# A change to a kernel

A Trainium2 kernel in raw Bass. Each change is traced through the code before it is run; then its result is given, and at the end why.

## The inputs

From the reference program:

~~~python
kernel_name = 'mk_adaln_ffn_d1_seqx_r2_e0f863'
~~~

The reference program's inputs, by name, type and shape:

~~~text
x: float32 [16, 512, 512]
itok_B_0_2: int32 [16]
L0_cond_W1: float32 [512, 128]
L0_cond_b1: float32 [128]
L0_cond_v: float32 [128]
L0_ffn_ln_gamma: float32 [512]
L0_ffn_ln_beta: float32 [512]
L0_ffn_fc1_q: int32 [512, 2048]
L0_ffn_fc1_scales: float32 [4, 2048]
L0_ffn_fc1_bias: float32 [2048]
L0_ffn_fc2_q: int32 [2048, 512]
L0_ffn_fc2_scales: float32 [16, 512]
L0_ffn_fc2_bias: float32 [512]
~~~

## The kernel

This version passes the check below. Parts that the changes do not touch are left out, as marked.

~~~python
from contextlib import ExitStack
import concourse.bass as bass
from concourse import mybir
ALU = mybir.AluOpType
ACT = mybir.ActivationFunctionType
AX_X = mybir.AxisListType.X
F32 = mybir.dt.float32
F32R = mybir.dt.float32r
I32 = mybir.dt.int32
P = 128
Q = 32
NEG = -1e30
EPS = 1e-5
def build(nc, x, itok, cond_w, cond_b, cond_v, gamma, beta, fc1_q, fc1_s, fc1_b, fc2_q, fc2_s, fc2_b, out):
    B, S, D = x.shape
    F = fc1_q.shape[1]
    NJ = S // P
    ND = D // P
    NF = F // P
    NG = NF // ND
# ... lines 21 to 27 stand in the diff
            return ctx.enter_context(nc.sbuf_tensor(name, shape, dt))
        def sem(name):
            return ctx.enter_context(nc.semaphore(name))
        with ExitStack() as raw:
            q1, s1, q2, s2 = (raw.enter_context(nc.sbuf_tensor(name, shape, dt)) for name, shape, dt in (
                ("fc1_codes", [P, ND, F], I32), ("fc1_scaled", [P, ND, F], F32),
                ("fc2_codes", [P, NF, D], I32), ("fc2_scaled", [P, NF, D], F32)))
        w1_hi = sb("w1_hi", [P, ND, F], F32R)
        w1_lo = sb("w1_lo", [P, ND, F], F32R)
        w2_hi = sb("w2_hi", [P, NF, D], F32R)
        w2_lo = sb("w2_lo", [P, NF, D], F32R)
        wc_hi = sb("wc_hi", [P, ND, P], F32R)
        wc_lo = sb("wc_lo", [P, ND, P], F32R)
        hT_hi = sb("hT_hi", [P, ND, S], F32R)
        hT_lo = sb("hT_lo", [P, ND, S], F32R)
        xt = [sb(f"x{p}", [P, NJ, D]) for p in range(2)]
        scratch = sb("scratch", [P, NJ * SLOT])
        xs_hi = [sb(f"xs_hi{i}", [P, D], F32R) for i in range(2)]
        xs_lo = [sb(f"xs_lo{i}", [P, D], F32R) for i in range(2)]
        with ExitStack() as shared:
            h_f = [shared.enter_context(nc.sbuf_tensor(f"h_f{i}", [P, S], F32)) for i in range(2)]
        part_hi = sb("part_hi", [P, S], F32R)
        part_lo = sb("part_lo", [P, S], F32R)
        coef = sb("coef", [P, S], F32R)
        u_rows = sb("u_rows", [P, D], F32R)
        u_sums = sb("u_sums", [P, Q])
        e_all = sb("e_all", [P, NJ, Q])
        y_f = [sb(f"y_f{i}", [P, S]) for i in range(2)]
        y_hi = [sb(f"y_hi{i}", [P, S], F32R) for i in range(2)]
        y_lo = [sb(f"y_lo{i}", [P, S], F32R) for i in range(2)]
        b2h = sb("b2h", [P, D])
        ident = sb("ident", [P, P])
        v_bc = sb("v_bc", [P, P])
        sgn = sb("sgn", [P, P])
        ident_q = sb("ident_q", [P, Q])
        row_kind = sb("row_kind", [P, 4])
        sgn_blk = sb("sgn_blk", [P, NJ])
        pen_sel = sb("pen_sel", [P, NJ])
        pen_own = sb("pen_own", [P, NJ])
        ones = sb("ones", [P, Q])
        b1c = sb("b1c", [P, 1])
        v_col = sb("v_col", [P, 1])
        gam = sb("gam", [P, ND])
        bet = sb("bet", [P, ND])
        b1 = sb("b1", [P, NF])
        tok_i = sb("tok_i", [P, B], I32)
        tok = sb("tok", [P, B])
        is0 = sb("is0", [P, B])
        is1 = sb("is1", [P, B])
# ... lines 77 to 82 stand in the diff
        par = sb("par", [P, B, 8])
        cur = sb("cur", [P, 8])
        pen_p = sb("pen_p", [P, P])
        columns4 = sb("columns4", [P, 12 * NJ])
        taken = iter(range(12))
        def small():
            k = next(taken)
            return columns4[:, k * NJ:(k + 1) * NJ]
        pen_c = small()
        blk_max = small()
        s_col = small()
# ... lines 94 to 96 left out
        dcnt = small()
        c_row = small()
        stats = sb("stats", [P, NJ, 6])
        mv = sb("mv", [P, NJ, 2])
        ve = small()
        nt = small()
        rs_i = small()
        rstd = [small() for _ in range(2)]
        th = scratch[:, 0:S]
        sc_row = scratch[:, SLOT:SLOT + S]
        fwd = scratch[:, 2 * SLOT:2 * SLOT + S + 1]
# ... lines 108 to 115 stand in the diff
            return ap.rearrange("p (j n) -> p j n", j=NJ)
        def f32(ap):
            return ap.bitcast(F32)
        def bank(name):
            return ctx.enter_context(nc.psum_tensor(name, [P, 512], F32))
# ... lines 121 to 127 stand in the diff
        x_in = [[sem(f"x_in{p}_{J}") for J in range(NJ)] for p in range(2)]
        stored = [sem(f"stored{J}") for J in range(NJ)]
        pool_const = sem("pool_const")
        dve_const = sem("dve_const")
# ... lines 132 to 138 stand in the diff
        xt_ready = sem("xt_ready")
        at_done = sem("at_done")
        tanh_done = sem("tanh_done")
        sc_mm = sem("sc_mm")
        sc_ready = sem("sc_ready")
        args_ready = sem("args_ready")
        exp_done = sem("exp_done")
        pc_ready = sem("pc_ready")
        xs_ready = sem("xs_ready")
        xs_used = sem("xs_used")
        usum_done = sem("usum_done")
# ... lines 150 to 159 left out
        h_ready = sem("h_ready")
# ... lines 161 to 169 left out
        final_done = sem("final_done")
        last_rows = sem("last_rows")
        LAST = 2 * NF - 4
        PE_PLAN = {3: [("T", 0)], 4: [("AT", 0), ("T", 1)], 5: [("AT", 1), ("T", 2)], 6: [("AT", 2), ("T", 3)],
                   7: [("AT", 3)], 8: [("SC", 0)], 14: [("USUM", 0), ("U", 0)], 16: [("DSUM", 0)],
                   18: [("PZ", 0)], 19: [("PZ", 1)], 20: [("PZ", 2)], 21: [("PZ", 3)]}
        ACT_PLAN = {3: [("XT", 0)], 4: [("XT", 1)], 5: [("XT", 2)], 6: [("XT", 3)], 7: [("TANH", 0)],
                    8: [("SC", 0)], 12: [("EXP", 0)], 14: [("U", 0)], 18: [("PZ", 0)], 19: [("PZ", 1)],
                    20: [("PZ", 2)], 21: [("PZ", 3)]}
        DVE_PLAN = {3: [("XT", 0)], 4: [("XT", 1)], 5: [("XT", 2)], 6: [("XT", 3)], 7: [("PAR", 0)],
                    8: [("SCAN", 0)], 9: [("COLS", 0)], 10: [("ROWMAX", 0)], 11: [("ARGS", 0)], 12: [("XS", 0)],
# ... lines 181 to 199 stand in the diff
            return isinstance(b, int) and b == B - 1
# ... lines 201 to 223 stand in the diff
            x_dram = x.rearrange("b (j p) d -> (b j) p d", p=P)
            out_dram = out.rearrange("b (j p) d -> (b j) p d", p=P)
            def load_x(a, p):
                for J in range(NJ):
                    sp.dma_start(xt[p][:, J, :], x_dram[bass.ds(a * NJ + J, 1), :, :].rearrange("a p d -> p (a d)")).then_inc(x_in[p][J], 16)
# ... lines 229 to 251 stand in the diff
                for J in range(NJ):
                    sp.wait_ge(stored[J], b * 16)
                    sp.dma_start(xt[p][:, J, :], x_dram[bass.ds((b + 1) * NJ + J, 1), :, :].rearrange("a p d -> p (a d)")).then_inc(x_in[p][J], 16)
            with sp.Fori(0, B // 2 - 1) as i:
                turn(i * 2 + 1, 0)
                turn(i * 2 + 2, 1)
            for b in (B - 2, B - 1):
                for J in range(NJ):
                    store(b, b % 2, J)
            for J in range(NJ):
                sp.wait_ge(stored[J], 16 * B)
        @block.gpsimd
        def _(pool):
            done = [0]
            def link(ins):
# ... lines 267 to 310 stand in the diff
                stage_a(i * 2 + 2, 0)
# ... lines 312 to 328 stand in the diff
                act.wait_ge(sc_mm, a + 1)
                copy(sc_row, a_ps[0][:]).then_inc(sc_ready, 1)
            def exps(a, _):
                act.wait_ge(args_ready, a + 1)
                nc.scalar.activation(e_all[:, :, 0:3], e_arg[:].rearrange("p (j o) -> p j o", o=1).to_broadcast([P, NJ, 3]),
                                     ACT.Exp).then_inc(exp_done, 1)
                nc.scalar.activation(c_f, c_f, ACT.Exp, bias=m_col[:, 0:1]).then_inc(exp_done, 1)
                for J in range(NJ):
                    blk = p_f[:, J * P:(J + 1) * P]
                    nc.scalar.activation(blk, blk, ACT.Exp, bias=s_col[:, J:J + 1]).then_inc(exp_done, 1)
            def u_hi_part(a, _):
                act.wait_ge(u_done, a + 1)
                copy(u_rows[:], a_ps[0][:]).then_inc(u_hi, 1)
            def pool_rows(a, J):
                if J == 0:
                    act.wait_ge(c_ready, a + 1)
                act.wait_ge(pz_done, a * NJ + (J + 1))
                nc.scalar.activation(pooled[J], a_ps[J % 2][:], ACT.Copy, scale=c_row[:, J:J + 1]).then_inc(pooled_done, 1)
            def h_scaled(a, c):
                act.wait_ge(h_tr, a * ND + (c + 1))
                if c >= 2:
                    act.wait_ge(hT_done, a * ND + (c - 1))
                nc.scalar.activation(h_f[c % 2][:], a_ps[c % 2][:], ACT.Identity, bias=bet[:, c:c + 1],
                                     scale=gam[:, c:c + 1]).then_inc(h_affine, 1)
            steps = {"XT": xt_hi_part, "TANH": tanh, "SC": scores, "EXP": exps, "U": u_hi_part, "PZ": pool_rows}
            def silu(b, k):
                act.wait_ge(fc1_done, b * NF + (k + 1))
# ... lines 356 to 365 stand in the diff
                nc.scalar.activation(hi, wf, ACT.Copy, scale=1.0 if g < ND else 0.5).then_inc(w_unit[g], 1)
# ... lines 367 to 379 stand in the diff
                            steps[name](b + 1, n)
                if with_a:
# ... lines 382 to 391 stand in the diff
            for c in range(ND):
                h_scaled(0, c)
            ffn(0, True, True)
            ffn(1, True)
            with act.Fori(1, B // 2 - 1) as i:
                ffn(i * 2, True)
                ffn(i * 2 + 1, True)
            ffn(B - 2, True)
            ffn(B - 1, False)
        @block.vector
        def _(dve):
            v = nc.vector
            done = [0]
            def link(ins):
                done[0] += 1
                ins.then_inc(dve_const, 1)
# ... lines 408 to 444 stand in the diff
                def count(self, ins):
                    self.n += 1
                    ins.then_inc(dve_step, 1)
                def wait(self):
                    dve.wait_ge(dve_step, self.base + self.n)
                def __call__(self, ins):
                    self.count(ins)
                    self.wait()
# ... lines 453 to 462 stand in the diff
                v.tensor_tensor(lo, xt[p][:, n, :], f32(hi), ALU.subtract).then_inc(xs_ready, 1)
            def params(a, _, p, ch):
                flat = par[:].rearrange("p b k -> p (b k)")
                ch(v.tensor_copy(cur[:], flat[:, bass.ds(a * 8, 8)]))
                ch(v.tensor_scalar(pen_p[:], sgn[:], cur[:, 0:1], NEG, ALU.is_equal, ALU.mult))
                ch(v.tensor_scalar(pen_c[:], sgn_blk[:], cur[:, 0:1], NEG, ALU.is_equal, ALU.mult))
                ch(v.tensor_tensor(pen_c[:], pen_c[:], pen_own[:], ALU.min))
            def scans(a, _, p, ch):
                dve.wait_ge(sc_ready, a + 1)
                ch(v.memset(fwd[:, 0:1], NEG))
                ch(v.memset(bwd[:, S:S + 1], NEG))
                ch(v.tensor_tensor_scan(fwd[:, 1:S + 1], sc_row, sc_row, NEG, ALU.max, ALU.max))
                ch(v.tensor_tensor_scan(bwd[:, 0:S][:, ::-1], sc_row[:, ::-1], sc_row[:, ::-1], NEG, ALU.max, ALU.max))
            def columns(a, _, p, ch):
                ch(v.tensor_reduce(blk_max[:], by_block(sc_row), AX_X, ALU.max))
                ch(v.tensor_tensor(by_block(th), by_block(sc_row), ident[:].rearrange("p (o n) -> p o n", o=1).to_broadcast([P, NJ, P]), ALU.mult))
                ch(v.tensor_reduce(s_col[:], by_block(th), AX_X, ALU.add))
                ch(v.tensor_tensor(e_arg[:], s_col[:], blk_max[:], ALU.subtract))
                ch(v.tensor_tensor(m_sel[:], blk_max[:], pen_sel[:], ALU.add))
                ch(v.tensor_reduce(m_col[:], m_sel[:], AX_X, ALU.max))
            def row_max(a, _, p, ch):
                ch(v.tensor_tensor(th, fwd[:, 0:S], bwd[:, 1:S + 1], ALU.max))
                ch(v.tensor_scalar(sc_row, fwd[:, 1:S + 1], cur[:, 1:2], None, ALU.add))
                ch(v.scalar_tensor_tensor(sc_row, bwd[:, 0:S], cur[:, 2:3], sc_row, ALU.add, ALU.max))
                ch(v.scalar_tensor_tensor(sc_row, th, cur[:, 3:4], sc_row, ALU.add, ALU.max))
            def exp_args(a, _, p, ch):
                ch(v.tensor_tensor(by_block(p_f), pen_p[:].rearrange("p (o n) -> p o n", o=1).to_broadcast([P, NJ, P]), by_block(sc_row), ALU.subtract))
                v.tensor_tensor(by_block(c_f), pen_c[:].rearrange("p (n o) -> p n o", o=1).to_broadcast([P, NJ, P]), by_block(sc_row),
                                ALU.subtract).then_inc(args_ready, 1)
            def split_pc(a, _, p, ch):
                dve.wait_ge(exp_done, a * 6 + 6)
                ch(v.tensor_copy(part_hi[:], p_f))
                ch(v.tensor_tensor(part_lo[:], p_f, f32(part_hi[:]), ALU.subtract))
                ch(v.tensor_copy(coef[:], c_f))
                v.scalar_tensor_tensor(coef[:], f32(coef[:]), row_kind[:, 1:2], c_f, ALU.mult, ALU.add).then_inc(pc_ready, 1)
            def move_usum(a, _, p, ch):
                dve.wait_ge(usum_done, a + 1)
                v.tensor_scalar(u_sums[:], a_ps[1][:, 0:1].to_broadcast([P, Q]), row_kind[:, 3:4], None, ALU.mult).then_inc(usum_ready, 1)
            def row_scale(a, _, p, ch):
                dve.wait_ge(dsum_done, a + 1)
                ch(v.tensor_tensor(by_block(th[:, 0:P]), by_block(a_ps[1][:, 0:P]),
                                   ident_q[:].rearrange("p (o n) -> p o n", o=1).to_broadcast([P, NJ, Q]), ALU.mult))
                ch(v.tensor_reduce(dcnt[:], by_block(th[:, 0:P]), AX_X, ALU.add))
                ch(v.tensor_tensor(dcnt[:], dcnt[:], cur[:, 4:4 + NJ], ALU.mult))
                v.reciprocal(c_row[:], dcnt[:]).then_inc(c_ready, 1)
            def split_u(a, _, p, ch):
                dve.wait_ge(u_hi, a + 1)
                v.scalar_tensor_tensor(u_rows[:], f32(u_rows[:]), row_kind[:, 2:3], a_ps[0][:], ALU.mult, ALU.add).then_inc(u_ready, 1)
# ... lines 511 to 513 left out
            def row_rstd(a, _, p, ch):
# ... lines 515 to 518 left out
                ch(v.tensor_tensor(ve[:], mv[:, :, 1], ve[:], ALU.add))
                ch(v.tensor_scalar(rs_i[:].bitcast(I32), ve[:].bitcast(I32), 1, None, ALU.logical_shift_right))
                ch(v.tensor_scalar(rstd[0][:].bitcast(I32), rs_i[:].bitcast(I32), -1.0, float(0x5f3759df), ALU.mult, ALU.add))
                for n in range(3):
                    y, new = rstd[n % 2], rstd[(n + 1) % 2]
                    ch(v.tensor_tensor(nt[:], y[:], y[:], ALU.mult))
                    ch(v.scalar_tensor_tensor(nt[:], nt[:], -0.5, ve[:], ALU.mult, ALU.mult))
                    ch(v.scalar_tensor_tensor(new[:], nt[:], 1.5, y[:], ALU.add, ALU.mult))
            def normalise(a, _, p, ch):
                for J in range(NJ):
                    dve.wait_ge(res_added, a * NJ + (J + 1))
                    v.tensor_scalar(pooled[J], pooled[J], mv[:, J, 0:1], rstd[1][:, J:J + 1], ALU.subtract,
                                    ALU.mult).then_inc(h_ready, 1)
            def split_h(a, c):
                dve.wait_ge(h_affine, a * ND + (c + 1))
                if c == 0 and not is_first(a):
                    dve.wait_ge(fc1_done, a * NF)
                f = h_f[c % 2][:]
                v.tensor_copy(hT_hi[:, c, :], f).then_inc(hT_hi_done, 1)
                dve.wait_ge(hT_hi_done, a * ND + (c + 1))
                v.tensor_tensor(hT_lo[:, c, :], f, f32(hT_hi[:, c, :]), ALU.subtract).then_inc(hT_done, 1)
            steps = {"XT": xt_lo_part, "PAR": params, "SCAN": scans, "COLS": columns, "ROWMAX": row_max,
                     "ARGS": exp_args, "PC": split_pc, "USUM": move_usum, "DSUM": row_scale,
                     "XS": split_x, "U": split_u, "LN": row_stats, "RSTD": row_rstd, "H": normalise}
            def dequantise(g):
# ... lines 544 to 549 stand in the diff
                    dve.wait_ge(fc2_done, b * NF + (k - 1))
                v.tensor_copy(y_hi[k % 2][:], y_f[k % 2][:]).then_inc(yhi_done, 1)
                dve.wait_ge(yhi_done, b * NF + (k + 1))
                v.tensor_tensor(y_lo[k % 2][:], y_f[k % 2][:], f32(y_hi[k % 2][:]), ALU.subtract).then_inc(split_done, 1)
            def finish(b, p):
                if not is_last(b):
                    dve.wait_ge(fc2_done, b * NF + NF)
                for r in range(NJ):
                    if is_last(b):
                        dve.wait_ge(last_rows, r + 1)
                    dve.wait_ge(bias_added, b * NJ + (r + 1))
                    v.tensor_tensor(xt[p][:, r, :], z_ps[r][:], xt[p][:, r, :], ALU.add).then_inc(final_done, 1)
# ... lines 562 to 569 stand in the diff
                    if first:
                        for name, g in DVE_LATE.get(h, []):
# ... lines 572 to 578 stand in the diff
                if with_a:
                    assert ch.n == A_STEPS, ch.n
                    for c in range(ND):
                        split_h(b + 1, c)
# ... lines 583 to 593 stand in the diff
            ffn(0, 0, True, True)
            ffn(1, 1, True)
            with dve.Fori(1, B // 2 - 1) as i:
                ffn(i * 2, 0, True)
                ffn(i * 2 + 1, 1, True)
            ffn(B - 2, 0, True)
            ffn(B - 1, 1, False)
        @block.tensor
        def _(pe):
            mm = nc.tensor.matmul
            def transpose_x(a, s, p):
# ... lines 605 to 627 stand in the diff
            def u_sum(a, _, p):
                pe.wait_ge(exp_done, a * 6 + 1)
                for L in range(NJ):
                    rows, place = quadrant(L)
                    last = mm(a_ps[0][rows, :], e_all[:, L, :], xt[p][:, L, :], start=True, stop=True, **place)
                last.then_inc(u_done, 1)
            def e_sums(a, _, p):
                pe.wait_ge(exp_done, a * 6 + 1)
                for L in range(NJ):
                    rows, place = quadrant(L)
                    last = mm(a_ps[1][rows, 0:2], e_all[:, L, :], ones[:, 0:2], start=True, stop=True, **place)
                last.then_inc(usum_done, 1)
            def p_sums(a, _, p):
                pe.wait_ge(exp_done, a * 6 + 6)
                pe.wait_ge(usum_ready, a + 1)
                for n, (left, right) in enumerate(((ones, p_f), (u_sums, c_f))):
                    for q in range(P // Q):
                        rows, place = quadrant(q)
                        last = mm(by_block(a_ps[1][rows, 0:P]), left[:], by_block(right)[:, :, rows],
                                  start=(n == 0), stop=(n == 1), **place)
                last.then_inc(dsum_done, 1)
            def pool_block(a, J, p):
                o, cols = a_ps[J % 2][:], slice(J * P, (J + 1) * P)
# ... lines 651 to 653 left out
                elif J == 1:
# ... lines 655 to 658 left out
                hi, lo = xs_buffers(a, J)
                mm(o, part_hi[:, cols], hi, start=True, stop=False)
                mm(o, part_hi[:, cols], lo, start=False, stop=False)
                mm(o, part_lo[:, cols], hi, start=False, stop=False).then_inc(xs_used, 1)
                mm(o, coef[:, cols], u_rows[:], start=False, stop=True).then_inc(pz_done, 1)
            def transpose_h(a, c):
                if c == 0:
                    pe.wait_ge(h_ready, a * NJ + NJ)
                if c >= 2:
                    pe.wait_ge(h_affine, a * ND + (c - 1))
                for J in range(NJ):
                    last = nc.tensor.transpose(a_ps[c % 2][:, J * P:(J + 1) * P], pooled[J][:, c * P:(c + 1) * P], ident[:])
                last.then_inc(h_tr, 1)
            steps = {"T": transpose_x, "AT": project, "SC": scores, "U": u_sum, "USUM": e_sums, "DSUM": p_sums,
                     "PZ": pool_block}
# ... lines 674 to 685 stand in the diff
                last.then_inc(fc1_done, 1)
            def fc2(b, k):
                if is_first(b) and k % NG == 0:
                    pe.wait_ge(w_unit[ND + k // NG], 3)
                pe.wait_ge(split_done, b * NF + (k + 1))
                if k == 0 and not is_first(b):
                    pe.wait_ge(final_done, b * NJ)
                for r in range(NJ):
                    rows = slice(r * P, (r + 1) * P)
                    mm(z_ps[r][:], y_hi[k % 2][:, rows], w2_hi[:, k, :], start=(k == 0), stop=False)
                    mm(z_ps[r][:], y_hi[k % 2][:, rows], w2_lo[:, k, :], start=False, stop=False)
                    last = mm(z_ps[r][:], y_lo[k % 2][:, rows], w2_hi[:, k, :], start=False, stop=(k == NF - 1))
                    if is_last(b) and k == NF - 1:
                        last.then_inc(last_rows, 1)
                if not (is_last(b) and k == NF - 1):
                    last.then_inc(fc2_done, 1)
            def ffn(b, p, with_a):
                for h in range(LAST):
# ... lines 704 to 707 left out
                    if with_a:
                        for name, n in PE_PLAN.get(h, []):
                            steps[name](b + 1, n, 1 - p)
                if with_a:
                    transpose_h(b + 1, 0)
                    transpose_h(b + 1, 1)
                fc2(b, NF - 2)
                if with_a:
                    transpose_h(b + 1, 2)
                    transpose_h(b + 1, 3)
                fc2(b, NF - 1)
# ... lines 719 to 725 stand in the diff
                transpose_h(0, c)
            fc1(0, 0)
            fc1(0, 1)
            ffn(0, 0, True)
            ffn(1, 1, True)
            with pe.Fori(1, B // 2 - 1) as i:
                ffn(i * 2, 0, True)
                ffn(i * 2 + 1, 1, True)
            ffn(B - 2, 0, True)
            ffn(B - 1, 1, False)
# ... lines 736 to 738 left out
def kernel(**inputs):
# ... lines 740 to 745 left out
    for name in _INS:
        a = _np.ascontiguousarray(inputs[name])
        arrays[f"in_{name}_dram"] = a
        args.append(nc.dram_tensor(f"in_{name}_dram", a.shape, _mybir.dt.from_np(a.dtype), kind="ExternalInput").ap())
    shape = arrays["in_x_dram"].shape
    args.append(nc.dram_tensor("out_0_dram", shape, _mybir.dt.float32, kind="ExternalOutput").ap())
# ... lines 752 to 754 left out
~~~

## The check

Each version is built for the chip and then run in the instruction-level simulator with its race detector on. The run must end, and the outputs must be finite and agree with the reference within bounds. A version can fail by a data race, a semaphore race, a deadlock, NaN or inf, wrong values, a read of memory that it has not written, or a refusal by the build. The simulator fills memory that was never written with NaN and refuses most reads of bytes that still belong to an earlier tile.

## Change 1, to the kernel above

~~~diff
--- before.py
+++ after.py
@@ -21,7 +21,7 @@
     assert tuple(cond_w.shape) == (D, P)
     assert S == 512 and D == 512 and NJ == 4 and ND == 4 and NF == 16 and B % 2 == 0
     SLOT = 514
-    POOL_CONSTS = 15
+    POOL_CONSTS = 7
     A_STEPS = 50
     with ExitStack() as ctx:
         def sb(name, shape, dt=F32):
@@ -77,6 +77,8 @@
         row_i = sb("row_i", [P, NJ], I32)
         blk_i = sb("blk_i", [P, NJ], I32)
         blk_d = sb("blk_d", [P, NJ])
+        part_i = sb("part_i", [P, 2], I32)
+        part_f = sb("part_f", [P, 2])
         row_f = sb("row_f", [P, NJ])
         row_a = sb("row_a", [P, NJ])
         row_b = sb("row_b", [P, NJ])
@@ -108,8 +110,6 @@
         bwd = scratch[:, 3 * SLOT:3 * SLOT + S + 1]
         p_f = scratch[:, 2 * SLOT:2 * SLOT + S]
         c_f = scratch[:, 3 * SLOT:3 * SLOT + S]
-        kinds = scratch[:, 0:4 * P].rearrange("p (k n) -> p k n", k=4)
-        kinds_d = scratch[:, 2 * SLOT:2 * SLOT + 4 * P].rearrange("p (k n) -> p k n", k=4)
         pooled = [scratch[:, J * SLOT:J * SLOT + D] for J in range(NJ)]
         wc_f = scratch[:, SLOT:SLOT + ND * P]
         def by_block(ap):
@@ -121,7 +121,9 @@
         z_ps = [bank(f"z_ps{r}") for r in range(NJ)]
         y_ps = [bank(f"y_ps{i}") for i in range(2)]
         a_ps = [bank(f"a_ps{i}") for i in range(2)]
+        wc_in = sem("wc_in")
         cond_in = sem("cond_in")
+        v_ready = sem("v_ready")
         const_in = sem("const_in")
         tok_in = sem("tok_in")
         bias_in = sem("bias_in")
@@ -132,7 +134,6 @@
         dve_step = sem("dve_step")
         cond_ready = sem("cond_ready")
         w_in = [sem(f"w_in{g}") for g in range(2 * ND)]
-        codes_f = sem("codes_f")
         w_unit = [sem(f"w_unit{g}") for g in range(2 * ND)]
         xt_tr = sem("xt_tr")
         xt_hi = sem("xt_hi")
@@ -181,19 +182,17 @@
                     13: [("PC", 0)], 14: [("USUM", 0)], 15: [("U", 0), ("XS", 1)], 16: [("DSUM", 0)],
                     18: [("LN", 0), ("XS", 2)], 19: [("LN", 1), ("XS", 3)], 20: [("LN", 2)], 21: [("LN", 3)],
                     22: [("RSTD", 0)], 23: [("H", 0)]}
-        PE_FIRST = [("T", 0), ("T", 1), ("AT", 0), ("T", 2), ("AT", 1), ("T", 3), ("AT", 2), ("AT", 3), ("SC", 0),
-                    ("USUM", 0), ("U", 0), ("DSUM", 0),
+        PE_FIRST = [("AT", 0), ("AT", 1), ("AT", 2), ("AT", 3), ("SC", 0), ("USUM", 0), ("U", 0), ("DSUM", 0),
                     ("PZ", 0), ("PZ", 1), ("PZ", 2), ("PZ", 3)]
-        ACT_FIRST = [("XT", 0), ("XT", 1), ("XT", 2), ("XT", 3), ("TANH", 0), ("C", 0), ("SC", 0), ("C", 1), ("H", 0),
-                     ("C", 2), ("EXP", 0), ("H", 1), ("U", 0), ("C", 3), ("H", 2), ("PZ", 0), ("PZ", 1),
-                     ("PZ", 2), ("PZ", 3), ("H", 3), ("C", 4)]
-        DVE_FIRST = [("XT", 0), ("XT", 1), ("KINDS", 0), ("XT", 2), ("XT", 3), ("PAR", 0), ("XS", 0),
-                     ("SCAN", 0), ("COLS", 0), ("ROWMAX", 0), ("ARGS", 0), ("XS", 1), ("USUM", 0), ("PC", 0),
-                     ("U", 0), ("XS", 2), ("XS", 3), ("DSUM", 0), ("L", 0), ("L", 1), ("LN", 0), ("LN", 1), ("LN", 2), ("LN", 3),
-                     ("RSTD", 0), ("H", 0), ("L", 2)]
-        POOL_FIRST = [0, 1, 2, 3]
-        DVE_LATE = {0: [("D", 5)], 1: [("D", 6)], 2: [("L", 5)], 7: [("L", 6)], 13: [("D", 7)], 20: [("L", 7)]}
-        ACT_LATE = {0: [("H", 5)], 2: [("H", 6)], 15: [("H", 7)]}
+        ACT_FIRST = [("XT", 0), ("XT", 1), ("XT", 2), ("XT", 3), ("TANH", 0), ("SC", 0), ("W", 0), ("EXP", 0), ("U", 0),
+                     ("PZ", 0), ("PZ", 1), ("PZ", 2), ("W", ND), ("PZ", 3)]
+        DVE_FIRST = [("XT", 0), ("XT", 1), ("XT", 2), ("XT", 3), ("PAR", 0), ("D", 0), ("SCAN", 0), ("COLS", 0),
+                     ("ROWMAX", 0), ("ARGS", 0), ("XS", 0), ("XS", 1), ("USUM", 0), ("PC", 0), ("U", 0), ("DSUM", 0),
+                     ("XS", 2), ("XS", 3), ("L", 0), ("LN", 0), ("D", ND), ("LN", 1), ("LN", 2), ("LN", 3),
+                     ("RSTD", 0), ("H", 0), ("L", ND)]
+        DVE_LATE = {0: [("D", 1)], 1: [("D", 5)], 2: [("L", 1)], 3: [("D", 2), ("L", 5)], 4: [("D", 6)], 5: [("L", 2)],
+                    6: [("L", 6)], 15: [("D", 3)], 16: [("D", 7)], 17: [("L", 3)], 19: [("L", 7)]}
+        ACT_LATE = {1: [1], 2: [5], 4: [2], 5: [6], 16: [3], 17: [7]}
         def is_first(a):
             return isinstance(a, int) and a == 0
         def is_last(b):
@@ -201,23 +200,15 @@
         def xs_buffers(a, n):
             return (hT_hi[:, n, :], hT_lo[:, n, :]) if is_first(a) else (xs_hi[n % 2][:], xs_lo[n % 2][:])
         def xt_buffers(a, s):
-            if is_first(a) and s % 2:
-                return y_ps[0], y_hi[0], y_lo[0]
-            return a_ps[0], part_hi, part_lo
-        def xt_behind(a):
-            return 2 if is_first(a) else 1
+            if is_first(a):
+                return z_ps[s][:], hT_hi[:, s, :], hT_lo[:, s, :]
+            return a_ps[0][:], part_hi[:], part_lo[:]
         def w_views(g):
+            part = slice((g % ND) * NG, (g % ND + 1) * NG)
             if g < ND:
-                return q1[:, g, :], s1[:, g, :], w1_hi[:, g, :], w1_lo[:, g, :]
-            rows = slice((g - ND) * NG, (g - ND + 1) * NG)
-            return tuple(t[:, rows, :].rearrange("p k d -> p (k d)") for t in (q2, s2, w2_hi, w2_lo))
-        def w_lo_part(engine, e, g):
-            _, wf, hi, lo = w_views(g)
-            e.wait_ge(w_unit[g], 2)
-            if g < ND:
-                engine.tensor_tensor(lo, wf, f32(hi), ALU.subtract).then_inc(w_unit[g], 1)
-            else:
-                engine.scalar_tensor_tensor(lo, wf, 0.5, f32(hi), ALU.mult, ALU.subtract).then_inc(w_unit[g], 1)
+                cols = slice(part.start * P, part.stop * P)
+                return tuple(t[:, :, cols] for t in (q1, s1, w1_hi, w1_lo))
+            return tuple(t[:, part, :] for t in (q2, s2, w2_hi, w2_lo))
         block = ctx.enter_context(nc.Block())
         @block.sync
         def _(sp):
@@ -229,23 +220,27 @@
             def store(b, p, J):
                 sp.wait_ge(final_done, b * NJ + (J + 1))
                 sp.dma_start(out_dram[bass.ds(b * NJ + J, 1), :, :].rearrange("a p d -> p (a d)"), xt[p][:, J, :]).then_inc(stored[J], 16)
-            sp.dma_start(tok_i[:], itok.rearrange("(o d) -> o d", o=1).to_broadcast([P, B])).then_inc(tok_in, 16)
-            sp.dma_start(wc_f.rearrange("p (c a) -> p c a", c=ND), cond_w.rearrange("(c p) a -> p c a", p=P)).then_inc(cond_in, 16)
+            def load_w1(g):
+                cols = slice(g * NG * P, (g + 1) * NG * P)
+                sp.dma_start(q1[:, :, cols], fc1_q[:, cols].rearrange("(c p) f -> p c f", p=P)).then_inc(w_in[g], 16)
+                sp.dma_start(s1[:, :, cols], fc1_s[:, cols].rearrange("(o k) f -> o k f", o=1).to_broadcast([P, ND, NG * P])).then_inc(w_in[g], 16)
+            def load_w2(g):
+                rows = slice(g * NG, (g + 1) * NG)
+                sp.dma_start(q2[:, rows, :], fc2_q[g * NG * P:(g + 1) * NG * P, :].rearrange("(k p) d -> p k d", p=P)).then_inc(w_in[ND + g], 16)
+                sp.dma_start(s2[:, rows, :], fc2_s[rows, :].rearrange("(o k) d -> o k d", o=1).to_broadcast([P, NG, D])).then_inc(w_in[ND + g], 16)
             load_x(0, 0)
-            sp.dma_start(v_col[:], cond_v.rearrange("(p o) -> p o", o=1)).then_inc(cond_in, 16)
-            sp.dma_start(b1c[:], cond_b.rearrange("(p o) -> p o", o=1)).then_inc(cond_in, 16)
+            load_w1(0)
+            load_w2(0)
             sp.dma_start(gam[:], gamma.rearrange("(c p) -> p c", p=P), allow_slow_non_contiguous=True).then_inc(const_in, 16)
             sp.dma_start(bet[:], beta.rearrange("(c p) -> p c", p=P), allow_slow_non_contiguous=True).then_inc(const_in, 16)
             sp.dma_start(b1[:], fc1_b.rearrange("(c p) -> p c", p=P), allow_slow_non_contiguous=True).then_inc(const_in, 16)
             sp.dma_start(b2h[:], fc2_b.rearrange("(o d) -> o d", o=1).to_broadcast([P, D])).then_inc(bias_in, 16)
-            for c in range(ND):
-                sp.dma_start(q1[:, c, :], fc1_q[c * P:(c + 1) * P, :]).then_inc(w_in[c], 16)
-                sp.dma_start(s1[:, c, :], fc1_s[c:c + 1, :].to_broadcast([P, F])).then_inc(w_in[c], 16)
-            for g in range(ND):
-                rows = slice(g * NG, (g + 1) * NG)
-                sp.dma_start(q2[:, rows, :], fc2_q[g * NG * P:(g + 1) * NG * P, :].rearrange("(k p) d -> p k d", p=P)).then_inc(w_in[ND + g], 16)
-                sp.dma_start(s2[:, rows, :], fc2_s[rows, :].rearrange("(o k) d -> o k d", o=1).to_broadcast([P, NG, D])).then_inc(w_in[ND + g], 16)
+            load_w1(1)
+            load_w2(1)
             load_x(1, 1)
+            for g in range(2, ND):
+                load_w1(g)
+                load_w2(g)
             def turn(b, p):
                 for J in range(NJ):
                     store(b - 1, p, J)
@@ -267,44 +262,32 @@
                 done[0] += 1
                 ins.then_inc(pool_const, 1)
                 pool.wait_ge(pool_const, done[0])
+            link(nc.gpsimd.iota(row_i[:], pattern=[[P, NJ]], base=0, channel_multiplier=1))
+            link(nc.gpsimd.iota(blk_i[:], pattern=[[1, NJ]], base=0, channel_multiplier=0))
             link(nc.gpsimd.memset(ident[:], 0.0))
             link(nc.gpsimd.affine_select(out=ident[:], in_=ident[:], compare_op=ALU.not_equal, fill=1.0, base=0,
                                          pattern=[[-1, P]], channel_multiplier=1))
-            link(nc.gpsimd.iota(row_i[:], pattern=[[P, NJ]], base=0, channel_multiplier=1))
             link(nc.gpsimd.memset(sgn[:], 0.0))
             link(nc.gpsimd.affine_select(out=sgn[:], in_=sgn[:], compare_op=ALU.is_ge, fill=1.0, base=0,
                                          pattern=[[-1, P]], channel_multiplier=1))
             link(nc.gpsimd.affine_select(out=sgn[:], in_=sgn[:], compare_op=ALU.is_ge, fill=-1.0, base=0,
                                          pattern=[[1, P]], channel_multiplier=-1))
-            link(nc.gpsimd.iota(blk_i[:], pattern=[[1, NJ]], base=0, channel_multiplier=0))
-            link(nc.gpsimd.memset(kinds, 0.0))
-            for L in range(NJ):
-                link(nc.gpsimd.memset(kinds[:, 0, L * Q:(L + 1) * Q], float(L)))
-            for kind, row, value in ((1, 2, -1.0), (2, 1, -1.0), (3, 0, 1.0)):
-                link(nc.gpsimd.memset(kinds[:, kind, :].rearrange("p (q n) -> p q n", n=Q)[:, :, row:row + 1], value))
             assert done[0] == POOL_CONSTS
-            def scale_codes(g):
-                q, sc, _, _ = w_views(g)
-                pool.wait_ge(codes_f, g + 1)
-                nc.gpsimd.tensor_tensor(sc, q.bitcast(F32), sc, ALU.mult).then_inc(w_unit[g], 1)
             def residual(a, p, J):
                 pool.wait_ge(pooled_done, a * NJ + (J + 1))
                 nc.gpsimd.tensor_tensor(xt[p][:, J, :], xt[p][:, J, :], pooled[J], ALU.add).then_inc(res_added, 1)
             def bias(a, p, J):
                 pool.wait_ge(res_added, a * NJ + (J + 1))
+                if J == 0:
+                    pool.wait_ge(h_ready, a * NJ + NJ)
                 nc.gpsimd.tensor_tensor(xt[p][:, J, :], xt[p][:, J, :], b2h[:], ALU.add).then_inc(bias_added, 1)
             def stage_a(a, p):
                 for J in range(NJ):
                     residual(a, p, J)
-                if is_first(a):
-                    w_lo_part(nc.gpsimd, pool, 3)
-                    scale_codes(ND)
                 for J in range(NJ):
                     bias(a, p, J)
             pool.wait_ge(bias_in, 16)
             link(nc.gpsimd.tensor_scalar(b2h[:], b2h[:], 0.5, None, ALU.mult))
-            for g in POOL_FIRST:
-                scale_codes(g)
             stage_a(0, 0)
             with pool.Fori(0, B // 2 - 1) as i:
                 stage_a(i * 2 + 1, 1)
@@ -312,17 +295,21 @@
             stage_a(B - 1, 1)
         @block.scalar
         def _(act):
+            act.dma_start(wc_f.rearrange("p (c a) -> p c a", c=ND), cond_w.rearrange("(c p) a -> p c a", p=P)).then_inc(wc_in, 16)
+            act.dma_start(tok_i[:], itok.rearrange("(o d) -> o d", o=1).to_broadcast([P, B])).then_inc(tok_in, 16)
+            act.dma_start(v_col[:], cond_v.rearrange("(p o) -> p o", o=1)).then_inc(cond_in, 16)
+            act.dma_start(b1c[:], cond_b.rearrange("(p o) -> p o", o=1)).then_inc(cond_in, 16)
             def copy(o, i):
                 return nc.scalar.activation(o, i, ACT.Copy)
             def xt_hi_part(a, s):
                 act.wait_ge(xt_tr, a * NJ + (s + 1))
-                if s >= xt_behind(a):
-                    act.wait_ge(at_done, a * NJ + (s + 1 - xt_behind(a)))
+                if s >= 1 and not is_first(a):
+                    act.wait_ge(at_done, a * NJ + s)
                 bank, hi, _ = xt_buffers(a, s)
-                copy(hi[:], bank[:]).then_inc(xt_hi, 1)
+                copy(hi, bank).then_inc(xt_hi, 1)
             def tanh(a, _):
                 if is_first(a):
-                    act.wait_ge(cond_in, 16 * 3)
+                    act.wait_ge(cond_in, 16 * 2)
                 act.wait_ge(at_done, a * NJ + NJ)
                 nc.scalar.activation(th, a_ps[1][:], ACT.Tanh, bias=b1c[:, 0:1]).then_inc(tanh_done, 1)
             def scores(a, _):
@@ -356,10 +343,6 @@
                 if k >= 2 or not is_first(b):
                     act.wait_ge(split_done, b * NF + (k - 1))
                 nc.scalar.activation(y_f[k % 2][:], y_ps[k % 2][:], ACT.Silu, bias=b1[:, k:k + 1]).then_inc(silu_done, 1)
-            def float_codes(g):
-                q = w_views(g)[0]
-                act.wait_ge(w_in[g], 32)
-                nc.scalar.activation(q.bitcast(F32), q, ACT.Copy, bias=-128.0).then_inc(codes_f, 1)
             def w_hi_part(g):
                 _, wf, hi, _ = w_views(g)
                 act.wait_ge(w_unit[g], 1)
@@ -367,13 +350,11 @@
             def ffn(b, with_a, first=False):
                 for k in range(2):
                     silu(b, k)
-                    if first and k == 0:
-                        w_hi_part(ND)
                 for h in range(LAST):
                     if h % 2 == 0:
                         silu(b, h // 2 + 2)
                     if first:
-                        for _, g in ACT_LATE.get(h, []):
+                        for g in ACT_LATE.get(h, []):
                             w_hi_part(g)
                     if with_a:
                         for name, n in ACT_PLAN.get(h, []):
@@ -382,10 +363,8 @@
                     for c in range(ND):
                         h_scaled(b + 1, c)
             for name, n in ACT_FIRST:
-                if name == "H":
+                if name == "W":
                     w_hi_part(n)
-                elif name == "C":
-                    float_codes(n)
                 else:
                     steps[name](0, n)
             act.wait_ge(const_in, 16 * 3)
@@ -408,37 +387,41 @@
                 dve.wait_ge(dve_const, done[0])
             link(v.memset(e_all[:], 0.0))
             link(v.memset(ones[:], 1.0))
-            dve.wait_ge(tok_in, 16)
-            link(v.tensor_copy(tok[:], tok_i[:]))
-            link(v.tensor_scalar(is0[:], tok[:], 0.0, None, ALU.is_equal))
-            link(v.tensor_scalar(is1[:], tok[:], 1.0, None, ALU.is_equal))
-            link(v.tensor_tensor(par[:, :, 0], is1[:], is0[:], ALU.subtract))
-            link(v.tensor_scalar(par[:, :, 1], tok[:], 0.0, NEG, ALU.not_equal, ALU.mult))
-            link(v.tensor_scalar(par[:, :, 2], tok[:], 1.0, NEG, ALU.not_equal, ALU.mult))
-            link(v.tensor_scalar(par[:, :, 3], par[:, :, 0], 0.0, NEG, ALU.not_equal, ALU.mult))
-            dve.wait_ge(pool_const, 3)
+            dve.wait_ge(pool_const, 2)
+            link(v.tensor_scalar(part_i[:, 0:1], row_i[:, 0:1], 5, None, ALU.logical_shift_right))
+            link(v.tensor_scalar(part_i[:, 1:2], row_i[:, 0:1], Q - 1, None, ALU.bitwise_and))
+            link(v.tensor_copy(part_f[:], part_i[:]))
+            for kind, row, value in ((1, 2, -1.0), (2, 1, -1.0), (3, 0, 1.0)):
+                link(v.tensor_scalar(row_kind[:, kind:kind + 1], part_f[:, 1:2], float(row), value, ALU.is_equal, ALU.mult))
+            link(v.tensor_copy(blk_d[:], blk_i[:]))
+            link(v.tensor_scalar(blk_d[:], blk_d[:], part_f[:, 0:1], None, ALU.subtract))
+            link(v.tensor_scalar(sgn_blk[:], blk_d[:], 1.0, -1.0, ALU.min, ALU.max))
+            link(v.tensor_scalar(pen_sel[:], blk_d[:], 0.0, NEG, ALU.not_equal, ALU.mult))
+            link(v.tensor_scalar(pen_own[:], blk_d[:], 0.0, NEG, ALU.is_equal, ALU.mult))
             link(v.tensor_copy(row_f[:], row_i[:]))
             link(v.tensor_scalar(row_a[:], row_f[:], float(S - 2), None, ALU.subtract))
             link(v.tensor_scalar(row_b[:], row_f[:], -1.0, 1.0, ALU.mult, ALU.add))
-            for J in range(NJ):
-                cnt = par[:, :, 4 + J]
-                link(v.tensor_scalar(cnt, is0[:], row_a[:, J:J + 1], float(S - 1), ALU.mult, ALU.add))
-                link(v.scalar_tensor_tensor(cnt, is1[:], row_b[:, J:J + 1], cnt, ALU.mult, ALU.add))
-            dve.wait_ge(cond_in, 16 * 3)
-            link(v.tensor_copy(v_bc[:], v_col[:, 0:1].to_broadcast([P, P])))
+            dve.wait_ge(wc_in, 16)
             wc_flat = [t[:].rearrange("p c a -> p (c a)") for t in (wc_hi, wc_lo)]
             link(v.tensor_copy(wc_flat[0], wc_f))
             v.tensor_tensor(wc_flat[1], wc_f, f32(wc_flat[0]), ALU.subtract).then_inc(cond_ready, 1)
-            def partition_kinds():
+            def token_params():
+                dve.wait_ge(cond_in, 16 * 2)
+                v.tensor_copy(v_bc[:], v_col[:, 0:1].to_broadcast([P, P])).then_inc(v_ready, 1)
+                dve.wait_ge(tok_in, 16)
+                link(v.tensor_copy(tok[:], tok_i[:]))
+                link(v.tensor_scalar(is0[:], tok[:], 0.0, None, ALU.is_equal))
+                link(v.tensor_scalar(is1[:], tok[:], 1.0, None, ALU.is_equal))
+                link(v.tensor_tensor(par[:, :, 0], is1[:], is0[:], ALU.subtract))
+                link(v.tensor_scalar(par[:, :, 1], tok[:], 0.0, NEG, ALU.not_equal, ALU.mult))
+                link(v.tensor_scalar(par[:, :, 2], tok[:], 1.0, NEG, ALU.not_equal, ALU.mult))
+                link(v.tensor_scalar(par[:, :, 3], par[:, :, 0], 0.0, NEG, ALU.not_equal, ALU.mult))
+                for J in range(NJ):
+                    cnt = par[:, :, 4 + J]
+                    link(v.tensor_scalar(cnt, is0[:], row_a[:, J:J + 1], float(S - 1), ALU.mult, ALU.add))
+                    link(v.scalar_tensor_tensor(cnt, is1[:], row_b[:, J:J + 1], cnt, ALU.mult, ALU.add))
                 dve.wait_ge(pool_const, POOL_CONSTS)
-                link(v.tensor_tensor(kinds_d, kinds, ident[:].rearrange("p (o n) -> p o n", o=1).to_broadcast([P, 4, P]), ALU.mult))
-                link(v.tensor_reduce(row_kind[:], kinds_d, AX_X, ALU.add))
                 link(v.tensor_reduce(ident_q[:], ident[:].rearrange("p (q n) -> p n q", n=Q), AX_X, ALU.add))
-                link(v.tensor_copy(blk_d[:], blk_i[:]))
-                link(v.tensor_scalar(blk_d[:], blk_d[:], row_kind[:, 0:1], None, ALU.subtract))
-                link(v.tensor_scalar(sgn_blk[:], blk_d[:], 1.0, -1.0, ALU.min, ALU.max))
-                link(v.tensor_scalar(pen_sel[:], blk_d[:], 0.0, NEG, ALU.not_equal, ALU.mult))
-                link(v.tensor_scalar(pen_own[:], blk_d[:], 0.0, NEG, ALU.is_equal, ALU.mult))
             class Chain:
                 def __init__(self, a):
                     self.base, self.n = a * A_STEPS, 0
@@ -453,10 +436,12 @@
             def xt_lo_part(a, s, p, ch):
                 dve.wait_ge(xt_hi, a * NJ + (s + 1))
                 bank, hi, lo = xt_buffers(a, s)
-                v.tensor_tensor(lo[:], bank[:], f32(hi[:]), ALU.subtract).then_inc(xt_ready, 1)
+                v.tensor_tensor(lo, bank, f32(hi), ALU.subtract).then_inc(xt_ready, 1)
             def split_x(a, n, p, ch):
                 dve.wait_ge(x_in[p][n], a * 8 + (16 - 8 * p))
-                if not is_first(a):
+                if is_first(a):
+                    dve.wait_ge(at_done, NJ)
+                else:
                     dve.wait_ge(xs_used, a * NJ + (n - 1))
                 hi, lo = xs_buffers(a, n)
                 ch(v.tensor_copy(hi, xt[p][:, n, :]))
@@ -544,6 +529,13 @@
                 q, sc, _, _ = w_views(g)
                 dve.wait_ge(w_in[g], 32)
                 v.scalar_tensor_tensor(sc, q, -128.0, sc, ALU.add, ALU.mult).then_inc(w_unit[g], 1)
+            def w_lo_part(g):
+                _, wf, hi, lo = w_views(g)
+                dve.wait_ge(w_unit[g], 2)
+                if g < ND:
+                    v.tensor_tensor(lo, wf, f32(hi), ALU.subtract).then_inc(w_unit[g], 1)
+                else:
+                    v.scalar_tensor_tensor(lo, wf, 0.5, f32(hi), ALU.mult, ALU.subtract).then_inc(w_unit[g], 1)
             def split_y(b, k):
                 dve.wait_ge(silu_done, b * NF + (k + 1))
                 if k >= 2 or not is_first(b):
@@ -562,8 +554,6 @@
             def ffn(b, p, with_a, first=False):
                 ch = Chain(b + 1)
                 split_y(b, 0)
-                if first:
-                    w_lo_part(v, dve, ND)
                 for h in range(LAST + 1):
                     if h % 2 == 0:
                         split_y(b, h // 2 + 1)
@@ -572,7 +562,7 @@
                             if name == "D":
                                 dequantise(g)
                             else:
-                                w_lo_part(v, dve, g)
+                                w_lo_part(g)
                     if with_a:
                         for name, n in DVE_PLAN.get(h, []):
                             steps[name](b + 1, n, 1 - p, ch)
@@ -583,11 +573,13 @@
                 finish(b, p)
             ch = Chain(0)
             for name, n in DVE_FIRST:
-                if name == "L":
-                    w_lo_part(v, dve, n)
-                elif name == "KINDS":
-                    partition_kinds()
+                if name == "D":
+                    dequantise(n)
+                elif name == "L":
+                    w_lo_part(n)
                 else:
+                    if name == "PAR":
+                        token_params()
                     steps[name](0, n, 0, ch)
             for c in range(ND):
                 split_h(0, c)
@@ -605,23 +597,32 @@
                 if s == 0:
                     for J in range(NJ):
                         pe.wait_ge(x_in[p][J], a * 8 + (16 - 8 * p))
-                if s >= xt_behind(a):
-                    pe.wait_ge(xt_ready, a * NJ + (s + 1 - xt_behind(a)))
+                if s >= 1:
+                    pe.wait_ge(xt_ready, a * NJ + s)
                 bank = xt_buffers(a, s)[0]
                 for J in range(NJ):
                     last = nc.tensor.transpose(bank[:, J * P:(J + 1) * P], xt[p][:, J, s * P:(s + 1) * P], ident[:])
                 last.then_inc(xt_tr, 1)
+            def transpose_first_x():
+                for J in range(NJ):
+                    pe.wait_ge(x_in[0][J], 16)
+                    for s in range(ND):
+                        last = nc.tensor.transpose(xt_buffers(0, s)[0][:, J * P:(J + 1) * P], xt[0][:, J, s * P:(s + 1) * P], ident[:])
+                        if J == NJ - 1:
+                            last.then_inc(xt_tr, 1)
             def project(a, s, p):
                 pe.wait_ge(xt_ready, a * NJ + (s + 1))
                 if s == 0 and is_first(a):
                     pe.wait_ge(cond_ready, 1)
                 o = a_ps[1][:]
                 _, hi, lo = xt_buffers(a, s)
-                mm(o, wc_hi[:, s, :], hi[:], start=(s == 0), stop=False)
-                mm(o, wc_hi[:, s, :], lo[:], start=False, stop=False)
-                mm(o, wc_lo[:, s, :], hi[:], start=False, stop=(s == ND - 1)).then_inc(at_done, 1)
+                mm(o, wc_hi[:, s, :], hi, start=(s == 0), stop=False)
+                mm(o, wc_hi[:, s, :], lo, start=False, stop=False)
+                mm(o, wc_lo[:, s, :], hi, start=False, stop=(s == ND - 1)).then_inc(at_done, 1)
             def scores(a, _, p):
                 pe.wait_ge(tanh_done, a + 1)
+                if is_first(a):
+                    pe.wait_ge(v_ready, 1)
                 mm(a_ps[0][:], v_bc[:], th, start=True, stop=True).then_inc(sc_mm, 1)
             def quadrant(q):
                 return slice(q * Q, (q + 1) * Q), dict(tile_position=(0, q * Q))
@@ -674,12 +675,12 @@
             def fc1(b, k):
                 if k >= 2 or not is_first(b):
                     pe.wait_ge(silu_done, b * NF + (k - 1))
+                if is_first(b) and k % NG == 0:
+                    pe.wait_ge(w_unit[k // NG], 3)
                 o, cols = y_ps[k % 2][:], slice(k * P, (k + 1) * P)
                 for c in range(ND):
                     if k == 0:
                         pe.wait_ge(hT_done, b * ND + (c + 1))
-                        if is_first(b):
-                            pe.wait_ge(w_unit[c], 3)
                     mm(o, w1_hi[:, c, cols], hT_hi[:, c, :], start=(c == 0), stop=False)
                     mm(o, w1_hi[:, c, cols], hT_lo[:, c, :], start=False, stop=False)
                     last = mm(o, w1_lo[:, c, cols], hT_hi[:, c, :], start=False, stop=(c == ND - 1))
@@ -719,7 +720,8 @@
                 if with_a:
                     fc1(b + 1, 0)
                     fc1(b + 1, 1)
-            pe.wait_ge(pool_const, 2)
+            pe.wait_ge(pool_const, 4)
+            transpose_first_x()
             for name, n in PE_FIRST:
                 steps[name](0, n, 0)
             for c in range(ND):
~~~

### Trace

1. Hunks in order.
- Header: `POOL_CONSTS` goes 15 → 7.
- Tiles: `part_i` and `part_f` [P,2] are added, and the `kinds` views are removed.
- Semaphores: `wc_in` and `v_ready` are added, `codes_f` removed.
- The FIRST and LATE plans are rewritten.
- `xt_buffers` for batch 0 becomes z_ps[s] with hT_hi/hT_lo[:, s]. `w_views` slices fc1 by 512 columns, and the old `w_lo_part` moves.
- SP: weight loads go by group. Four small loads move to the scalar queue.
- Pool: iotas come first, code scaling goes, and `bias` waits on `h_ready`.
- ACT: `float_codes` goes and the waits change.
- DVE: partition constants are computed directly, `token_params` is added, and `split_x` waits on `at_done`.
- PE: `transpose_first_x` is added, plus a `v_ready` wait, `w_unit[k // NG]` in fc1 and `pool_const` 4.

2. Pool constants. The links are two iotas, ident memset and select, then sgn memset and two selects: 2+2+3 = 7, as asserted. DVE's `wait_ge(pool_const, 2)` covers row_i and blk_i. PE's 4 covers ident. DVE's 7 comes before ident_q, sgn and ident are read, because `token_params` runs before PAR. Each link waits on itself, so the counts are exact.

3. Partition constants. row_i[:,0] = p. Shift by 5 gives p//32, and AND 31 gives p%32; both are int32 to int32, like the existing shift on rs_i. For p = 34, part_f = (1, 2), so row_kind[1] = -1 and columns 2 and 3 are zero, matching the old diagonal extraction. Is the unwritten row_kind column 0 read? The printed reads are 1:2, 2:3 and 3:4, and blk_d now subtracts part_f[:,0:1]. Every dependent pair has a `link` wait between.

4. Token parameters. tok_i, row_a, row_b and par have writers before PAR. v_bc increments `v_ready`, and PE waits on it before the first scores. `cond_in` now has two DMAs, and both waits ask for 32, the full count. `wc_in` has one DMA and a wait of 16; `tok_in` likewise. No partial count can pass.

5. Scratch. wc_f is floats 514..1025, the same bytes as sc_row. Can ACT write sc_row before DVE has read wc_f? `cond_ready` → project → `at_done` 4 → tanh → `sc_mm` → copy orders it. Nothing else uses those floats that early.

6. First transposes. For J=3, s=0..3, `xt_tr` reaches 1..4, and MATMULs complete in program order, so `xt_tr` 1 covers all four blocks of z_ps[0]. PE then writes z_ps[1] while ACT reads z_ps[0]; DVE reads z_ps[0] after `xt_hi` 1 while ACT reads z_ps[1]. Each z bank is handed PE → ACT → DVE. All transposes carry whole fp32 blocks with nothing accumulated. z_ps is next written by fc2(0,0), long after PE saw `xt_ready` 4 in project(3). Its start=True clears the bits.

7. hT as staging. ACT writes hT_hi[:, s], DVE writes hT_lo[:, s], and project reads both. `split_x(0, n)` overwrites slice n, and the new `dve.wait_ge(at_done, NJ)` means all four projections have finished reading. Later `split_h(0, c)` waits on `h_affine`, which follows `h_tr`, `h_ready`, `res_added`, `pooled_done` and `pz_done` 4. So the pooling reads are complete. Lines 651-658 are omitted, but that chain does not need them.

8. Aliases. The `raw` stack closes before w1_hi is allocated, so q1/s1/q2/s2 (32 KiB each) would share bytes with w1_hi/w1_lo/w2_hi/w2_lo. Does column slicing leak into another group? q1[:, :, 512g:512g+512] maps to the same slice of w1_hi, and s1 to w1_lo. D reads q and writes s (`w_unit` 1), ACT writes hi after 1, and DVE writes lo in place after 2. Each group touches only its own bytes, which its own `w_in[g]` ≥ 32 released. The same holds for w2 rows. h_f aliases part_hi/part_lo: ACT's XT(1,0) overwrites part_hi after `xt_tr` 5, which PE gives after fc1(0,0) waited `hT_done` 4. split_h's reads are therefore finished.

9. Weight coverage. D: 0,4,1,5,2,6,3,7. W: 0,4,1,5,2,6,3,7. L covers all eight. fc1_s[:, cols] broadcasts row c over partitions, as the old per-c load did. fc1(0,k) at k=0,4,8,12 waits `w_unit[0..3]` ≥ 3, before any matmul. These three-dimensional operands are legal for ACT and DVE.

10. Cycle question, first phase. DVE has D0 before SCAN; ACT has W0 after SC and before EXP, so D0 never depends on W0. L0 follows W0. LN0 needs pooled 0, which ACT issues before W4; D4 follows LN0, then W4, then PZ3, and LN3 needs PZ3. L4 is last and needs W4. USUM, PC, U and DSUM find their PE and ACT partners in order. No cycle appears.

11. Cycle question, ffn(0). The exact fc1/fc2 placement is omitted (704-707); the silu and split plan fits fc1(k) at h=2(k-2) and fc2(k) at 2k+1. D1 at DVE 0, W1 at ACT 1, L1 at DVE 2: split_y(2) ahead of it needs silu(2), hence fc1(2), not group 1. fc1(4) at 4 is served. Group 5: D at 1, W at 2, L at 3, before fc2(4) at 9. Group 2: 3, 4, 5, though W2 sits behind silu(4), which needs only group 1. Group 6: 4, 5, 6. Group 3: 15, 16, 17 against fc1(12) at 20. Group 7: 16, 17, 19 against fc2(12) at 25. ACT's W3 sits behind silu(10), which needs fc1(10) of group 2. These close.

12. Pool's new wait. bias(a,0) waits `h_ready` 4a+4. DVE's normalise needs `res_added` 4a+4, given by the four residuals issued before. DVE reaches H(a) at h=23 of ffn(a-1), before finish(a) needs `bias_added`, and finish(a-1) needs only earlier biases. For a=0, 1 and B-1 the order is the same.

13. Chain count. DVE_FIRST still holds every counted step once, so `dve_step` reaches 50 for base 50. Later batches keep `at_done` a·4+s and `xt_ready` a·4+s, the old values.

14. Space. Printed SBUF tiles add to about 210,456 B plus 48·B. Against about 212,800 B that leaves about 2,300 B before B's share and padding. The growth is 16 B raw, at most tens with padding, so refusal is unlikely. Semaphores rise by one net.

15. The riskiest new access is the staging in hT with its overwrite by `split_x`; `dve.wait_ge(at_done, NJ)` closes it. Next is the column-sliced alias of q1 and w1_hi, closed by identical slices and `w_unit`. No fault was found, so the forecast is a pass.

Verdict before the run: it passes the check (chance of passing: 87 in 100).

### Result

The version passed the check. It also gave the right result on a Trainium2 chip.

## Why change 1 passed

A near version read memory that it had not written, or went out of bounds:

~~~text
RuntimeError: Attempt to read data for sbuf tensor v_bc (id: 41) accessed memory that's uninitialized
~~~

From that version to this one:

~~~diff
--- before.py
+++ after.py
@@ -124,4 +124,5 @@
         wc_in = sem("wc_in")
         cond_in = sem("cond_in")
+        v_ready = sem("v_ready")
         const_in = sem("const_in")
         tok_in = sem("tok_in")
@@ -406,4 +407,6 @@
             v.tensor_tensor(wc_flat[1], wc_f, f32(wc_flat[0]), ALU.subtract).then_inc(cond_ready, 1)
             def token_params():
+                dve.wait_ge(cond_in, 16 * 2)
+                v.tensor_copy(v_bc[:], v_col[:, 0:1].to_broadcast([P, P])).then_inc(v_ready, 1)
                 dve.wait_ge(tok_in, 16)
                 link(v.tensor_copy(tok[:], tok_i[:]))
@@ -418,6 +421,4 @@
                     link(v.tensor_scalar(cnt, is0[:], row_a[:, J:J + 1], float(S - 1), ALU.mult, ALU.add))
                     link(v.scalar_tensor_tensor(cnt, is1[:], row_b[:, J:J + 1], cnt, ALU.mult, ALU.add))
-                dve.wait_ge(cond_in, 16 * 2)
-                link(v.tensor_copy(v_bc[:], v_col[:, 0:1].to_broadcast([P, P])))
                 dve.wait_ge(pool_const, POOL_CONSTS)
                 link(v.tensor_reduce(ident_q[:], ident[:].rearrange("p (q n) -> p n q", n=Q), AX_X, ALU.add))
@@ -621,4 +622,6 @@
             def scores(a, _, p):
                 pe.wait_ge(tanh_done, a + 1)
+                if is_first(a):
+                    pe.wait_ge(v_ready, 1)
                 mm(a_ps[0][:], v_bc[:], th, start=True, stop=True).then_inc(sc_mm, 1)
             def quadrant(q):
~~~

The easiest place to break is `v_bc`, read by the first `mm(a_ps[0][:], v_bc[:], th, start=True, stop=True)`.

In the passing kernel before the change, DVE filled `v_bc` under `link` before the operation that increments `cond_ready`. PE's `pe.wait_ge(cond_ready, 1)` in the first `project` therefore covered that write too.

The change moves the write into `token_params`, after the `cond_ready` increment and after four XT steps. From then on neither `cond_ready` nor `tanh_done` says anything about `v_bc`. The `tanh` wait on `cond_in` proves only that `v_col` and `b1c` have landed.

The new copy carries `.then_inc(v_ready, 1)`, and first-batch `scores` has `pe.wait_ge(v_ready, 1)`. Later batches need no new wait, since the value stays and PE runs in order.

The near version had neither, and wrote `v_bc` after `tok_in` and the whole chain of parameter links. Its message names uninitialized `v_bc`; the reader is likely that matmul, its only printed reader. Moving the copy first in `token_params` shortens the delay; the semaphore pair gives the order. The deciding rule comes from the code and the general skill rule that engines synchronise only through semaphores.

The trace in hindsight. The forecast was right. Step 4 decided it: "v_bc increments `v_ready`, and PE waits on it before the first scores", exactly the pair the near version lacked. It did not say that `cond_ready` used to cover this write, and step 15 ranked the hT staging and the q1/w1_hi alias as riskier.

Recounted: Pool links 2+2+3 = 7; D and W each cover eight groups; printed SBUF tiles 210,456 B plus 48 B times B, leaving about 2,300 B before B's share; semaphores up one net.

Step 11 rested on the left-out fc1/fc2 placement and step 14 left B's share and padding uncounted. The simulator pass settles both doubts for that run, deadlock and space; the correct chip result is separate evidence.

To carry over. When a compute write is moved later than the semaphore increment that used to cover it, list every other engine's first read of those bytes and find an increment on the write or on a later compute instruction or drain of its engine, and a wait on it before the read.
